# A change to a kernel

A Trainium2 kernel in raw Bass. Each change is traced through the code before it is run; then its result is given, and at the end why.

## The inputs

From the reference program:

~~~python
kernel_name = 'mk_seq_postln_d1_jaxref_r4_6ea376'
~~~

The reference program's inputs, by name, type and shape:

~~~text
L0_attn_x: float32 [1, 4096, 256]
L0_attn_Wqkv_w: float32 [256, 256]
L0_attn_Wqkv_b: float32 [256]
L0_attn_U: float32 [16, 32]
L0_attn_Wo_w: float32 [256, 256]
L0_ffn_w1_w: float32 [1024, 256]
L0_ffn_w1_s: float32 [1024]
L0_ffn_w2_w: float32 [1024, 256]
L0_ffn_w2_s: float32 [1024]
L0_ffn_h1_w: float32 [1024, 1024]
L0_ffn_h1_s: float32 [1024]
L0_ffn_h2_w: float32 [1024, 1024]
L0_ffn_h2_s: float32 [1024]
L0_ffn_w3_w: float32 [256, 1024]
L0_ffn_w3_s: float32 [256]
~~~

## The kernel

This version passes the check below. Parts that the changes do not touch are left out, as marked.

~~~python
import itertools
from contextlib import ExitStack
import numpy as np
import concourse.bass as bass
from concourse import mybir
F32, F32R, BF16, I32 = mybir.dt.float32, mybir.dt.float32r, mybir.dt.bfloat16, mybir.dt.int32
ALU = mybir.AluOpType
ACT = mybir.ActivationFunctionType
AX = mybir.AxisListType
P = 128
N, D, H = 4096, 256, 16
DK = D // H
HALF = DK // 2
NT = N // P
QW = 512
NQ = N // QW
TQ = QW // P
HT = NT // H
KT = N // P
DC = D // P
HID = 1024
HC = HID // P
VW = 32
BL = 4
NBLK = H // BL
KQ = 8
KEYS = KQ * P
QPB = KT // KQ
PAIRS = 2 * KT
NB_ALL = NQ * NBLK
SLOTS = 3
RING = 6
ROUND = 1.5 * 2.0 ** 23
EPS = 1e-5
YS = 2
XB, FB = 3, 4
WCHUNKS = (2 * DC * HID + 2 * HC * HID + HC * D) // QW
SUM_LOW, SUM_HIGH = 1e-26, 1e37
SHIFT = 0.04
WPIECES = [2 * DC * HID // QW, HC * HID // QW, HC * HID // QW, HC * D // QW]
XT, PR, KT_, KG, KN, KM, QT_, QN = "XT", "PR", "KT", "KG", "KN", "KM", "QT", "QN"
BEFORE = [(XT, 0, 0), (PR, 0, 0), (PR, 1, 0), (KT_, 0, 0), (KT_, 1, 0), (XT, 0, 1), (KG, 0, 0), (KG, 1, 0),
          (QT_, 0, 0), (QT_, 1, 0), (PR, 0, 1), (PR, 1, 1), (KN, 0, 0), (QN, 0, 0), (KT_, 0, 1), (KT_, 1, 1),
          (KG, 0, 1), (KG, 1, 1), (KN, 0, 1), (KM, 0, 1), (XT, 0, 2), (PR, 0, 2), (PR, 1, 2)]
VISITS = ((XT, 0, 2), (PR, 0, 4), (PR, 1, 6), (QT_, 0, 12), (QT_, 1, 14), (QN, 0, 17), (KT_, 0, 19), (KT_, 1, 21),
          (KG, 0, 24), (KG, 1, 26), (KN, 0, 29), (KM, 0, 33))
SETUP_AT = {3: (QT_, 0, 1), 5: (QT_, 1, 1), 8: (QN, 0, 1)}
for _g in range(2, NQ):
    for _what, _i, _u in VISITS:
        if (_what, _i, _g) not in BEFORE and (_what != KM or _g % 2):
            assert _u + KT * (_g - 2) not in SETUP_AT
            SETUP_AT[_u + KT * (_g - 2)] = (_what, _i, _g)
AFTER = {(PR, 1, 0): [("keys", 0), ("quantise", 1), ("queries", 0)], (PR, 1, 1): [("keys", 1)],
         (QN, 0, 0): [("quantise", 2)], (PR, 1, 2): [("queries", 1)], (QT_, 1, 1): [("queries", 2)]}
for _g in range(2, NQ):
    AFTER[QT_, 1, _g] = [("keys", _g)]
    if _g > 2:
        AFTER[PR, 1, _g] = [("queries", _g)]
    if _g < NQ - 1:
        AFTER[KG, 1, _g] = [("quantise", _g + 1)]
USE = {_v: _k for _k, _v in enumerate(BEFORE + [SETUP_AT[_u] for _u in sorted(SETUP_AT)])}
assert len(USE) == len(BEFORE) + len(SETUP_AT)
LATE_AT = {7: ((-3, 1), (-1, 1), (7, 3)), 13: ((3, 1), (6, 0), (13, 3)), 19: ((11, 0), (12, 0), (19, 3)),
           23: ((15, 0), (18, 0), (24, 3)), 31: ((21, 0), (23, 2), (31, 3))}
LATE_BLOCKS = range(6, NB_ALL - 1)
LATE = [KT * _b + _u for _b in LATE_BLOCKS for _u in LATE_AT if _b > 6 or _u > 13]
LATE_NUMBER = {_u: _k for _k, _u in enumerate(LATE)}
PLACES = {}
for _b in LATE_BLOCKS:
    for _u, _at in LATE_AT.items():
        if KT * _b + _u not in LATE_NUMBER:
            continue
        for _what, (_v, _place) in zip((0, 1, "sums"), _at):
            PLACES.setdefault((KT * _b + _v, _place), []).append((_what, KT * _b + _u))
ACT_PAIRS = [(_u, _s) for _u in range(NB_ALL * KT) for _s in range(1 if _u in LATE_NUMBER else 2)]
IN_UNIT = {}
for _p, (_u, _s) in enumerate(ACT_PAIRS):
    IN_UNIT.setdefault(_u, []).append(_p)
IN_RING = list(itertools.accumulate((int(_u not in LATE_NUMBER) for _u in range(NB_ALL * KT)), initial=0))
CHECK_UNITS = [KT * _b + _u for _b in range(1, 6) for _u in (3, 5, 10, 11, 13, 18, 20, 22, 23, 25)][:WCHUNKS]
PIECES = 4
PLACED_FROM = 205
FIRST_Y, FIRST_O, FIRST_X, FIRST_W = 6, (9, 12), (18, 21), 24
FIRST_LOAD = KT * (NB_ALL - 1) - 20
ROOT_BITS = 1597463007.0
POW2 = (-1.2068495750427246, 28.587703704833984, 353.92730712890625, 0.006471000611782074, -0.0013276472454890609,
        -1.2902637720108032)
LOG2E = 1.4426950408889634
TO_WHOLE = ROUND + 127.0
class Steps:
    def __init__(self, eng, sem, base=0):
        self.eng, self.sem, self.base, self.n = eng, sem, base, 0
    def did(self, ins):
        ins.then_inc(self.sem, 1)
        self.n += 1
    def settle(self):
        self.eng.wait_ge(self.sem, self.base + self.n)
def postln_block(nc, a, out):
    ctx = ExitStack()
    with ctx:
        def sb(name, shape, dt):
            return ctx.enter_context(nc.sbuf_tensor(name, shape, dt))
        def sem(name):
            return ctx.enter_context(nc.semaphore(name))
        KSD = nc.dram_tensor("KSD", (H, 2 * DK + 1, N), F32).ap()
        QSD = nc.dram_tensor("QSD", (H, 2 * DK + 2, N), F32).ap()
# ... lines 107 to 120 left out
        same = sb("same", [P, QW], F32)
        flag = sb("flag", [1, 2], I32)
        epsc = sb("epsc", [P, 1], F32)
        def scope(*shapes):
            with ExitStack() as life:
                return [life.enter_context(nc.sbuf_tensor(*shape)) for shape in shapes]
        def weight_tiles(life, exact):
            dt, tag = (F32R, "r") if exact else (F32, "f")
            return [life.enter_context(nc.sbuf_tensor(name + tag, shape, dt)) for name, shape in (
                ("w12", [P, 2, DC, HID]), ("wh1", [P, HC, HID]), ("wh2", [P, HC, HID]), ("w3", [P, HC, D]))]
        def mlp_memory(exact, weights):
            dt, tag, parts = (F32R, "r", 2) if exact else (F32, "f", 1)
            xb, yb, qb2, SL, hf, a, b, x1 = scope(
                ("xb" + tag, [P, XB * TQ, D], F32),
                ("yb" + tag, [P, TQ * D], F32),
                ("qb2" + tag, [P, TQ, D], BF16),
                ("SL" + tag, [P, 2, QW], F32),
                ("hf" + tag, [P, FB, QW], F32),
                ("hidden_a" + tag, [P, parts, HC, QW], dt),
                ("hidden_b" + tag, [P, parts, HC, QW], dt), ("x1T" + tag, [P, parts, DC, QW], dt))
            w12, h1, h2, w3 = weights
            return xb, yb, qb2, SL, hf, w12, [h1, h2], w3, [a, b], x1
        mlp = {}
        with ExitStack() as life:
            _, EXP = scope(("below_EXP", [P, (2 * DC + HC) * HID], F32), ("EXP", [P, 8, 2 * QW], F32))
            late_act, late_dve = [EXP[:, k, :] for k in (0, 1)], [EXP[:, k, :] for k in (2, 3)]
            ey, et, ee = [EXP[:, k, :] for k in (4, 5)], EXP[:, 6, :], EXP[:, 7, :]
            weights = weight_tiles(life, True)
            PB, KSL, QSL, V17, accS, Y, LS, rl, first_y, first_x = scope(
                ("PB", [P, RING, 2 * QW], F32),
                ("KSL", [P, 2, 2, KEYS], F32R),
                ("QSL", [P, 2, 2, QW], F32R),
                ("V17", [P, NT, H, DK + 1], F32),
                ("accS", [P, QW], F32),
# ... lines 155 to 176 left out
        PS = ctx.enter_context(nc.psum_tensor("PS", [P, 8, QW], F32))
        ACC, MISC = PS[:, 6, :], PS[:, 7, :]
        MISCB = MISC.bitcast(BF16).rearrange("p (a b) -> p a b", b=P)
        SGNB = PS[:, 4, :].bitcast(BF16).rearrange("p (a b) -> p a b", b=P)
        W = TD[:, 0:1024].rearrange("p (w c d) -> p w c d", w=2, d=D)
        WA = TD[:, 1024:2048].rearrange("p (w c d) -> p w c d", w=2, d=D)
        WB = TP[:, 0:1024].rearrange("p (w c d) -> p w c d", w=2, d=D)
        WSG = TP[:, 1024:1536].bitcast(BF16).rearrange("p (w c d) -> p w c d", w=2, d=D)
# ... lines 185 to 192 left out
        setup_full, setup_read = sem("setup_full"), sem("setup_read")
# ... lines 194 to 204 left out
        stored = sem("stored")
        poly_scores, poly_read, poly_ready, late_free, dve_e = (sem("poly_scores"), sem("poly_read"), sem("poly_ready"),
                                                                sem("late_free"), sem("dve_e"))
        def attempt(tag, rows):
            at = {name: sem(f"{name}_{tag}") for name in (
                "scores_ready", "probs_ready", "probs_free", "acc_saved", "y_ready", "dve_step")}
            for name in ("k_in", "q_in", "y_out"):
                at[name] = [sem(f"{name}{k}_{tag}") for k in range(2)]
            at["rows"] = rows
            return at
        def wait_alone(eng, *waits):
            waits = [(sem, value if isinstance(value, int) else eng.to_reg(value)) for sem, value in waits]
            eng.wait_ge(consts_in, 16)
            for sem, value in waits:
                eng.wait_ge(sem, value)
# ... lines 220 to 242 left out
        def maxima(v, s, m):
            s.did(v.tensor_scalar(m[:, 0, :], m[:, 0, :], 1e-6, None, ALU.max))
            s.settle()
            s.did(v.reciprocal(m[:, 1, :], m[:, 0, :]))
            s.did(v.tensor_scalar(m[:, 2, :], m[:, 0, :], 1.0 / 7.0, None, ALU.mult))
            s.settle()
        block = ctx.enter_context(nc.Block())
        K_DVE_F = {True: 50, False: 25}
        BEGUN = {True: 0, False: 1}
        FIRST_STEPS = 32
        def keys_in(at, n0, q):
            b, k = divmod(q, QPB)
            if at is first:
                return b * 128 + (64 if k < 2 else 128) + 32 * (b // NQ)
            return n0 * (QPB * 32) + (q // 2 + 1) * 64
        def scores_pe(pe, at, n0, pair):
            unit, s = divmod(pair, 2)
            b, kt = divmod(unit, KT)
            q, k = divmod(b * KT + kt, KQ)
            if s == 0 and k == 0:
                pe.wait_ge(at["k_in"][q % 2], keys_in(at, n0, q))
            if s == 0 and kt == 0:
                pe.wait_ge(at["q_in"][b % 2], n0 * 32 + (b // 2 + 1) * 64)
            for e in range(2):
                r = slice(64 * e, 64 * e + at["rows"])
                ins = pe.matmul(PS[:, 2 * (pair % SLOTS) + e, :], KSL[r, q % 2, s, k * P:(k + 1) * P],
                                QSL[r, b % 2, s, :], start=True, stop=True, tile_position=(64 * e, 0))
            ins.then_inc(at["scores_ready"], 1)
        def sums_pe(pe, at, unit, hb):
            kt = unit % KT
            c, u = divmod(kt, HT)
            for i in range(BL):
                h = hb * BL + i
                ins = pe.matmul(ACC[i * VW:i * VW + DK + 1, :], V17[:, HT * h + u, c, :],
                                PB[:, (2 * unit + i // 2) % RING, (i % 2) * QW:(i % 2 + 1) * QW],
                                start=kt == 0, stop=kt == KT - 1, tile_position=(0, i * VW))
            ins.then_inc(at["probs_free"], 1)
        def attend_pe(pe, at, n0, blocks, one):
# ... lines 281 to 292 left out
        def attend_act(act, at, n0, blocks, one):
            for pair in range(2 * blocks * KT):
                act.wait_ge(at["scores_ready"], n0 * PAIRS + (pair + 1 + one))
                if pair >= RING or one:
                    act.wait_ge(at["probs_free"], n0 * KT + (max(0, (pair - RING) // 2 + 1) + one))
                slot = 2 * (pair % SLOTS)
                act.activation(PB[:, pair % RING, :], PS[:, slot:slot + 2, :].rearrange("p a b -> p (a b)"),
                               ACT.Exp).then_inc(at["probs_ready"], 1)
# ... lines 301 to 316 left out
        y_rows = a["y"].rearrange("(n r) (q c) -> n (r q) c", n=NB_ALL, c=H * DK)
        def load_keys(sp, at, q, hb, rows=(0, 1)):
            k = q % QPB
            ks = KSD.rearrange("(s e) r k -> e r s k", e=2)
            for e in rows:
                for r0, r1, to in ((0, 2 * DK, 0), (DK, 2 * DK, 2 * DK)):
                    sp.dma_start(KSL[64 * e + to:64 * e + to + r1 - r0, q % 2, :, :].bitcast(F32),
                                 ks[e, r0:r1, 2 * hb:2 * hb + 2, k * KEYS:(k + 1) * KEYS]).then_inc(at["k_in"][q % 2], 16)
        def load_consts(sp, q, hb, came):
            ks = KSD.rearrange("(s e) r k -> e r s k", e=2)
            for e in range(2):
                sp.dma_start(KSL[64 * e + 3 * DK:64 * e + 3 * DK + 1, q % 2, :, :].bitcast(F32),
                             ks[e, 2 * DK:2 * DK + 1, 2 * hb:2 * hb + 2, 0:KEYS]).then_inc(came, 16)
        def load_queries(sp, at, b, hb, j, came=None):
            qs = QSD.rearrange("(s e) r k -> e r s k", e=2)
            for e in range(2):
                for r0, r1, to in ((0, DK, 0), (0, at["rows"] - DK, DK)):
                    sp.dma_start(QSL[64 * e + to:64 * e + to + r1 - r0, b % 2, :, :].bitcast(F32),
                                 qs[e, r0:r1, 2 * hb:2 * hb + 2, bass.ds(j * QW, QW)]).then_inc(came or at["q_in"][b % 2], 16)
        def attend_sp(sp, at, n0, j0, blocks, one):
            def spill(b):
                sp_wait(at["y_ready"], n0 + (b + 1 + one))
                row = y_rows[bass.ds(n0 + b, 1)].rearrange("a p c -> (a p) c") if one else y_rows[b]
                sp.dma_start(row, Y[:, b % YS, :, :].rearrange("p h f -> p (h f)")).then_inc(at["y_out"][b % YS], 16)
            def sp_wait(semaphore, value):
                if one:
                    wait_alone(sp, (semaphore, value))
                else:
                    sp.wait_ge(semaphore, value)
# ... lines 346 to 359 left out
        BANKS = (7, 0, 1, 2, 3, 4, 5)
# ... lines 361 to 398 left out
        def keys_stored(eng, g):
            if g == 1:
                for k in range(2):
                    eng.wait_ge(k_first[k], 64)
            eng.wait_ge(k_out[g], 64 if g == 1 else 128)
        def stored_before(eng, what, g):
            if what == KG:
                keys_stored(eng, g - 1)
            else:
                eng.wait_ge(q_out[g - 1], 80)
        def setup_act(act, what, i, g):
            use = USE[what, i, g]
            bank = PS[:, bank_number[use], :]
            if what in (XT, KT_, KG, QT_):
# ... lines 413 to 421 left out
                else:
                    hl, high = (khl, k_high) if what == KG else (qhl, q_high)
                    if i == 0 and g:
                        stored_before(act, what, g)
                    act.copy(hl[:, 0, i, :], bank).then_inc(high, 1)
            if what == KG and i == 1:
                act.wait_ge(k_high, 2 * g + 2)
                if g:
                    act.wait_ge(setup_full, USE[KN, 0, g - 1] + 1)
                act.activation(sqk[:, :, :], khl[:, 0, :, :].bitcast(F32), ACT.Abs).then_inc(k_abs, 1)
            if what == QT_ and i == 1:
                act.wait_ge(q_high, 2 * g + 2)
                if g:
                    act.wait_ge(setup_full, USE[QN, 0, g - 1] + 1)
                act.activation(sqq[:, :, :], qhl[:, 0, :, :].bitcast(F32), ACT.Abs).then_inc(q_abs, 1)
        def quantise(v, s, g):
            m = mx[:, g % 2, :, :]
            src = xg[:, g % 2, :, :]
            v.wait_ge(x_in[g % 2], 16 * (g // 2) + 16)
            s.did(v.tensor_reduce(m[:, 0, :], src, AX.X, ALU.max, apply_absolute_value=True))
            s.settle()
            maxima(v, s, m)
# ... lines 444 to 465 left out
        def keys_of(x):
            return x.rearrange("p i c f -> p (i c) f").rearrange("p (h k) f -> p h k f", h=TQ // HT)
# ... lines 468 to 483 left out
        def setup_dve(v, s, what, i, g):
            use = USE[what, i, g]
            bank = PS[:, bank_number[use], :]
            before = use < len(BEFORE)
            if what == XT:
                if before:
# ... lines 490 to 520 left out
            elif what in (KG, QT_):
                hl, high = (khl, k_high) if what == KG else (qhl, q_high)
                v.wait_ge(setup_full, use + 1)
                if i == 0 and g:
                    stored_before(v, what, g)
                    v.wait_ge(k_abs if what == KG else q_abs, g)
# ... lines 527 to 529 left out
                v.tensor_tensor(hl[:, 1, i, :], bank, hl[:, 0, i, :].bitcast(F32), ALU.subtract).then_inc(setup_read, 1)
                if not before and i == 1:
                    sq, there, total = (sqk, k_abs, KN) if what == KG else (sqq, q_abs, QN)
                    if g:
                        v.wait_ge(setup_full, USE[total, 0, g - 1] + 1)
                    v.scalar_tensor_tensor(sq[:, :, :], hl[:, 0, :, :].bitcast(F32), -1.0, hl[:, 0, :, :].bitcast(F32),
                                           ALU.mult, ALU.max).then_inc(there, 1)
            elif what == QN:
                v.wait_ge(setup_full, use + 1)
# ... lines 539 to 541 left out
            elif what == KN:
                v.wait_ge(setup_full, use + 1)
                v.tensor_reduce(kmp[:, 2 * g:2 * g + 2], bank[0:H, :].rearrange("p (u k) -> p u k", u=2), AX.X,
                                ALU.max).then_inc(setup_read, 1)
            elif what == KM:
                v.wait_ge(setup_full, use + 1)
                v.tensor_reduce(kmp[:, H:H + 1], bank[0:H, 0:H], AX.X, ALU.max).then_inc(setup_read, 1)
                v.wait_ge(setup_read, use + 1)
                if g > 1:
# ... lines 551 to 559 left out
        def store_keys(eng, g, p, halves=(0, 1)):
            for half in halves:
                for u in range(2):
                    eng.dma_start(KSD[2 * g + u, (1 - p) * DK:(2 - p) * DK, half * (N // 2):(half + 1) * (N // 2)].rearrange(
                        "f (c k) -> c f k", c=8), khl[:, p, half, u * 256:(u + 1) * 256].bitcast(F32)).then_inc(k_out[g], 16)
        def store_first_keys(eng, p, q):
            for u in range(2):
                eng.dma_start(KSD[2 + u, (1 - p) * DK:(2 - p) * DK, q * KEYS:(q + 1) * KEYS].rearrange(
                    "f (c k) -> c f k", c=4), khl[64 * q:64 * q + 64, p, 0, u * 256:(u + 1) * 256].bitcast(F32)).then_inc(
                        k_first[q], 16)
        def store_setup(sp, what, i, g):
            if what == XT and g + 1 < NQ and g:
                sp.wait_ge(x_used, g)
                load_x(sp, g + 1)
            if what == KG and i == 1:
                sp.wait_ge(setup_read, USE[KG, 1, g] + 1)
                if g == 1:
                    store_first_keys(sp, 1, 0)
                else:
                    for p in range(2):
                        store_keys(sp, g, p)
            if what == QT_ and i == 1:
                sp.wait_ge(setup_read, USE[QT_, 1, g] + 1)
                for p in range(2):
# ... lines 584 to 593 left out
                    return
                sp.wait_ge(consts_ready, b + 1)
                store_consts(sp, b)
        def store_consts(eng, b):
            eng.dma_start(KSD[BL * b:BL * b + BL, 2 * DK:2 * DK + 1, 0:KEYS].rearrange("h a k -> (h a) k"),
                          kcr[BL * b:BL * b + BL, :].bitcast(F32)).then_inc(consts_out[b], 16)
        x_rows = a["x"].rearrange("(t p) d -> p t d", p=P)
        def load_x(sp, g):
            sp.dma_start(xg[:, g % 2, :, :], x_rows[:, g * TQ:(g + 1) * TQ, :]).then_inc(x_in[g % 2], 16)
        def first_scores_pe(pe, at, pair):
            unit, s = ACT_PAIRS[pair]
            b, kt = divmod(unit, KT)
            q, k = divmod(unit, KQ)
            if s == 0 and k == 0:
                pe.wait_ge(at["k_in"][q % 2], keys_in(at, 0, q))
                if q < 2:
                    pe.wait_ge(consts_first[q], 64)
            if unit == 0 and s == 0:
                pe.wait_ge(q_first, 64)
            elif s == 0 and kt == 0:
                pe.wait_ge(at["q_in"][b % 2], (b // 2 + b % 2) * 64)
            for e in range(2):
                r = slice(64 * e, 64 * e + at["rows"])
                ins = pe.matmul(PS[:, 2 * (pair % SLOTS) + e, :], KSL[r, q % 2, s, k * P:(k + 1) * P],
                                QSL[r, b % 2, s, :], start=True, stop=True, tile_position=(64 * e, 0))
            ins.then_inc(at["scores_ready"], 1)
        def late_scores_pe(pe, at, unit, e):
            n = LATE_NUMBER[unit]
            b = unit // KT
            q, k = divmod(unit, KQ)
            pe.wait_ge(at["k_in"][q % 2], keys_in(at, 0, q))
            pe.wait_ge(at["q_in"][b % 2], (b // 2 + b % 2) * 64)
            if n == 0 and e == 0:
                pe.wait_ge(setup_read, len(USE))
            else:
                pe.wait_ge(poly_read, 2 * n + e)
            r = slice(64 * e, 64 * e + at["rows"])
            pe.matmul(MISC, KSL[r, q % 2, 1, k * P:(k + 1) * P], QSL[r, b % 2, 1, :], start=True, stop=True,
                      tile_position=(64 * e, 0)).then_inc(poly_scores, 1)
        def first_sums_pe(pe, at, unit):
            hb, kt = unit // KT // NQ, unit % KT
            c, u = divmod(kt, HT)
            if unit in LATE_NUMBER:
                pe.wait_ge(poly_ready, LATE_NUMBER[unit] + 1)
            pe.wait_ge(at["probs_ready"], IN_UNIT[unit][-1] + 1)
            for i in range(BL):
                h = hb * BL + i
                if unit in LATE_NUMBER:
                    probs = (late_act, late_dve)[i // 2][LATE_NUMBER[unit] % 2]
                else:
                    probs = PB[:, (2 * IN_RING[unit] + i // 2) % RING, :]
                ins = pe.matmul(ACC[i * VW:i * VW + DK + 1, :], V17[:, HT * h + u, c, :],
                                probs[:, (i % 2) * QW:(i % 2 + 1) * QW],
                                start=kt == 0, stop=kt == KT - 1, tile_position=(0, i * VW))
            ins.then_inc(late_free if unit in LATE_NUMBER else at["probs_free"], 1)
        def first_pe(pe, at):
            def place(unit, n):
                for what, late in PLACES.get((unit, n), []):
                    if what == "sums":
                        first_sums_pe(pe, at, late)
                    else:
                        late_scores_pe(pe, at, late, what)
            pe.wait_ge(setup_read, len(BEFORE))
            for pair in range(SLOTS):
                first_scores_pe(pe, at, pair)
            visits = {FIRST_Y: ("Y", 0)}
            for k in range(2):
                visits[FIRST_O[k]], visits[FIRST_X[k]] = ("O", k), ("X", k)
            for unit in range(NB_ALL * KT):
                place(unit, 0)
                for pair in IN_UNIT[unit]:
                    if pair + SLOTS < len(ACT_PAIRS):
                        pe.wait_ge(at["probs_ready"], pair + 1)
                        first_scores_pe(pe, at, pair + SLOTS)
                    if pair == IN_UNIT[unit][0]:
                        place(unit, 1)
                if unit in SETUP_AT:
                    setup_pe(pe, *SETUP_AT[unit])
                n = unit - KT * (NB_ALL - 1)
                if n == FIRST_Y:
                    pe.wait_ge(poly_read, 2 * len(LATE))
                if n in visits:
                    first_chunk_pe(pe, *visits[n], 0)
                if n == FIRST_W:
                    pe.wait_ge(fx1T_split, 2)
                    pe.wait_ge(least_weight, 1)
                    pe.transpose(MISC[0:1, 0:P], sm[:, 5, 1:2], ident[:, :]).then_inc(weights_T, 1)
                place(unit, 2)
                if unit % KT == 0:
                    pe.wait_ge(at["acc_saved"], unit // KT + 1)
                if unit not in LATE_NUMBER:
                    first_sums_pe(pe, at, unit)
                place(unit, 3)
        def first_act(act, at):
            for pair, (unit, s) in enumerate(ACT_PAIRS):
                act.wait_ge(at["scores_ready"], pair + 1)
                if unit in LATE_NUMBER:
                    if LATE_NUMBER[unit] == 0:
                        setup_left(act)
                    if LATE_NUMBER[unit] >= 2:
                        act.wait_ge(late_free, LATE_NUMBER[unit] - 1)
                    probs = late_act[LATE_NUMBER[unit] % 2]
                else:
                    n = 2 * IN_RING[unit] + s
                    if n >= RING:
                        act.wait_ge(at["probs_free"], (n - RING) // 2 + 1)
                    probs = PB[:, n % RING, :]
                slot = 2 * (pair % SLOTS)
                act.activation(probs, PS[:, slot:slot + 2, :].rearrange("p a b -> p (a b)"),
                               ACT.Exp).then_inc(at["probs_ready"], 1)
        def late_head_dve(v, k, e):
            v.wait_ge(poly_scores, 2 * k + e + 1)
            v.tensor_scalar(ey[k % 2][:, e * QW:(e + 1) * QW], MISC, LOG2E, -126.0, ALU.mult, ALU.max).then_inc(poly_read, 1)
        def exponentials_dve(v, s, unit):
            k = LATE_NUMBER[unit]
            y = ey[k % 2]
            if k == 0:
                setup_left(v)
                late_head_dve(v, 0, 0)
            late_head_dve(v, k, 1)
            v.wait_ge(poly_read, 2 * k + 2)
            s.did(v.tensor_scalar(et, y, 127.0, TO_WHOLE, ALU.min, ALU.add))
            s.settle()
            s.did(v.scalar_tensor_tensor(ee, et, TO_WHOLE, y, ALU.subtract, ALU.subtract))
            s.settle()
            s.did(v.scalar_tensor_tensor(y, ee, POW2[0], ee, ALU.add, ALU.mult))
            s.did(v.tensor_scalar(et.bitcast(I32), et.bitcast(I32), 23, None, ALU.logical_shift_left))
            s.settle()
            s.did(v.tensor_scalar(ee, ee, POW2[4], POW2[3], ALU.mult, ALU.add))
            s.did(v.scalar_tensor_tensor(y, y, POW2[1], y, ALU.add, ALU.mult))
            s.settle()
            if k + 1 < len(LATE):
                late_head_dve(v, k + 1, 0)
            s.did(v.scalar_tensor_tensor(y, y, POW2[2], ee, ALU.add, ALU.mult))
            s.settle()
            if k >= 2:
                v.wait_ge(late_free, k - 1)
            v.scalar_tensor_tensor(late_dve[k % 2], y, POW2[5], et, ALU.add, ALU.mult).then_inc(poly_ready, 1)
            v.wait_ge(poly_ready, k + 1)
        def check_dve(v, s, n):
            piece = wp[n % PIECES]
            v.wait_ge(wc_in[n % PIECES], 16 * (n // PIECES + 1))
            s.did(v.tensor_copy(wc16, piece))
            s.settle()
            s.did(v.tensor_tensor(wc[0], piece, wc16, ALU.is_equal))
            s.settle()
            s.did(v.tensor_tensor(same[:, :], same[:, :], wc[0], ALU.mult))
            s.settle()
            v.nop().then_inc(weights_checked, 1)
        def setup_left(eng):
            eng.wait_ge(setup_read, len(USE))
            eng.wait_ge(q_out[NQ - 1], 80)
            eng.wait_ge(k_out[NQ - 1], 128)
            eng.wait_ge(consts_out[NBLK - 1], 16)
        def first_dve(v, s, at):
            e, c, f = Steps(v, dve_e), Steps(v, dve_w), Steps(v, dve_f)
            for unit in range(NB_ALL * KT):
                if unit in SETUP_AT:
                    setup_dve(v, s, *SETUP_AT[unit])
                if unit == CHECK_UNITS[0]:
                    c.did(v.memset(same[:, :], 1.0))
                    c.settle()
                if unit in CHECK_UNITS:
                    check_dve(v, c, CHECK_UNITS.index(unit))
                if unit in LATE_NUMBER:
                    exponentials_dve(v, e, unit)
                n = unit - KT * (NB_ALL - 1)
                if n == 0:
                    check_sums_dve(v)
                    first_chunk_y_dve(v, f, 0)
                if n == FIRST_Y:
                    first_chunk_yT_dve(v, 0)
                for k in range(2):
                    if n == FIRST_O[k]:
                        first_chunk_o_dve(v, f, k, 0)
                    if n == FIRST_X[k]:
                        first_chunk_x_dve(v, f, k, 0)
                if n == FIRST_W:
                    v.wait_ge(weights_T, 1)
                    f.did(v.tensor_reduce(sm[0:1, 6, 1:2], MISC[0:1, 0:P], AX.X, ALU.min))
                    f.settle()
                    v.tensor_scalar(flag[:, 1:2], sm[0:1, 6, 1:2], -1.0, 1.0, ALU.mult, ALU.add).then_inc(exact_ready, 1)
# ... lines 776 to 797 left out
        def first_chunk_sp(sp):
            for s in range(4):
                sp.dma_start(first_y[s * VW:(s + 1) * VW, :].rearrange("p (h f) -> p h f", h=H),
                             y_v[0, s]).then_inc(fy_in, 16)
            for s in range(4):
                sp.dma_start(first_x[s * VW:(s + 1) * VW, :, :], x_v[0, s]).then_inc(fx_in, 16)
        def first_chunk_pe(pe, what, k, r):
# ... lines 805 to 810 left out
            elif what == "O":
# ... lines 812 to 814 left out
                for i in range(2):
                    for c in range(DC):
                        ins = pe.matmul(MISC[:, i * D:(i + 1) * D], qTb[:, (2 * k + i) * DC + c, :], sgn[:, 1, c, :],
                                        start=c == 0, stop=c == DC - 1)
                ins.then_inc(fo_ready, 1)
            else:
# ... lines 821 to 823 left out
                for i in range(TQ):
                    ins = pe.transpose(MISC[:, i * P:(i + 1) * P], yq[:, i, k * P:(k + 1) * P], ident[:, :])
                ins.then_inc(fx1T_ready, 1)
        def first_chunk_y_dve(v, s, r):
            yv = first_y[:, :].rearrange("p (h i f) -> p i h f", h=H, i=TQ)
            v.wait_ge(fy_in, 64 * r + 64)
            s.did(v.tensor_reduce(ma[:, 0, :], yv, AX.XY, ALU.max, apply_absolute_value=True))
            s.settle()
            maxima(v, s, ma)
            for i in range(TQ):
                s.did(v.tensor_scalar(yq[:, i, :].rearrange("p (h f) -> p h f", f=DK), yv[:, i, :, :],
                                      ma[:, 1, i:i + 1], 7.0, ALU.mult, ALU.mult))
            s.settle()
            v.tensor_scalar(first_qb, yq[:, :, :], ROUND, -ROUND, ALU.add, ALU.add).then_inc(fy_ready, 1)
            v.wait_ge(fy_ready, r + 1)
        def first_chunk_yT_dve(v, r):
            v.wait_ge(fyT_ready, r + 1)
            v.tensor_copy(qTb[:, :, :], MISCB[:, 0:8, :]).then_inc(fyT_saved, 1)
        def first_chunk_o_dve(v, s, k, r):
            v.wait_ge(fo_ready, 2 * r + k + 1)
            for i in range(2):
                ins = v.scalar_tensor_tensor(yq[:, 2 * k + i, :], MISC[:, i * D:(i + 1) * D],
                                             ma[:, 2, 2 * k + i:2 * k + i + 1], alpha[:, 1, :], ALU.mult, ALU.mult)
            ins.then_inc(fo_read, 1)
# ... lines 848 to 878 left out
        def first_chunk_x_dve(v, s, k, r):
            v.wait_ge(fx1T_ready, 2 * r + k + 1)
            s.did(v.tensor_copy(first_x1T[:, 0, k, :], MISC))
            s.settle()
            v.tensor_tensor(first_x1T[:, 1, k, :], MISC, first_x1T[:, 0, k, :].bitcast(F32),
                            ALU.subtract).then_inc(fx1T_split, 1)
            v.wait_ge(fx1T_split, 2 * r + k + 1)
        def first_chunk_again_pe(pe):
            for what, k in (("Y", 0), ("O", 0), ("O", 1), ("X", 0), ("X", 1)):
                first_chunk_pe(pe, what, k, 1)
            pe.wait_ge(fx1T_split, 4)
        def first_chunk_again_dve(v):
            s = Steps(v, dve_a)
            first_chunk_y_dve(v, s, 1)
            first_chunk_yT_dve(v, 1)
            for k in range(2):
                first_chunk_o_dve(v, s, k, 1)
            for k in range(2):
                first_chunk_x_dve(v, s, k, 1)
        def block_dve(v, at, b):
            sums = accS[:, :].rearrange("p (b f) -> p b f", f=VW)
            s = Steps(v, at["dve_step"], 2 * b)
            v.wait_ge(at["probs_free"], IN_RING[KT * b + KT])
            late = len([u for u in LATE if u < KT * b + KT])
            if late:
                v.wait_ge(late_free, late)
# ... lines 905 to 922 left out
        def scored(sp, at, q):
            sp.wait_ge(at["scores_ready"], IN_UNIT[KQ * q - 1][-1] + 1)
            n = 2 * len([u for u in LATE if u < KQ * q])
            if n:
                sp.wait_ge(poly_scores, n)
        def first_sp(sp, at):
            for unit in range(NB_ALL * KT):
                if unit - 1 in SETUP_AT:
                    store_setup(sp, *SETUP_AT[unit - 1])
                if unit % KQ == KQ - 2 and unit // KQ + 2 < NB_ALL * QPB:
                    q = unit // KQ + 2
                    b = q // QPB
                    others = b > 0 and b % NQ == 0
                    if q == 2:
                        keys_stored(sp, 1)
                    if others and q % QPB == 0:
                        for g in (2 * (b // NQ), 2 * (b // NQ) + 1):
                            keys_stored(sp, g)
                        sp.wait_ge(consts_out[b // NQ], 16)
                    scored(sp, at, q - 1)
                    load_keys(sp, at, q, b // NQ)
                    if others and q % QPB < 2:
                        load_consts(sp, q, b // NQ, at["k_in"][q % 2])
                if unit == FIRST_LOAD:
# ... lines 947 to 949 left out
                b = unit // KT
                if unit % KT == 17 and b + 1 < NB_ALL:
                    if b + 1 < NQ:
                        sp.wait_ge(q_out[b + 1], 80)
                    load_queries(sp, at, b + 1, (b + 1) // NQ, (b + 1) % NQ)
                if unit % KT == 3 and b > 0:
                    spill_first(sp, at, b - 1)
            spill_first(sp, at, NB_ALL - 1)
        def spill_first(sp, at, b):
            sp.wait_ge(at["y_ready"], b + 1)
            sp.dma_start(y_rows[b % NQ * NBLK + b // NQ], Y[:, b % YS, :, :].rearrange("p h f -> p (h f)")).then_inc(at["y_out"][b % YS], 16)
# ... lines 961 to 994 left out
        def maxima_dve(v):
            v.nop().then_inc(mrow_ready, 1)
            v.nop().then_inc(mrow_out, 1)
            with v.Fori(0, H) as h:
                for t in range(NT):
                    for k in range(2):
                        v.wait_ge(half_ready[k], h * NT + (t + 1))
                        v.tensor_reduce(rowmax[:, t, k:k + 1], halves[k], AX.X, ALU.max).then_inc(half_used[k], 1)
                for k in range(2):
                    v.wait_ge(half_used[k], h * NT + (NT + 1))
                v.tensor_reduce(negmax, rowmax, AX.X, ALU.max, negate=True).then_inc(negmax_ready, 1)
                v.wait_ge(negmaxT_ready, h + 1)
                v.wait_ge(mrow_out, h * 32 + 1)
# ... lines 1008 to 1025 left out
        def weight_piece(exact, n):
            w12, wh, w3 = mlp[exact][5:8]
            tiles = [w12[:, :, :, :].rearrange("p w c n -> p (w c n)"), wh[0][:, :, :].rearrange("p c n -> p (c n)"),
                     wh[1][:, :, :].rearrange("p c n -> p (c n)"), w3[:, :, :].rearrange("p c n -> p (c n)")]
            for k in range(4):
                if n < WPIECES[k]:
                    return tiles[k][:, n * QW:(n + 1) * QW], w_in[exact][k]
                n -= WPIECES[k]
# ... lines 1034 to 1049 left out
            def load_y(g):
                for s in range(4):
                    sp.dma_start(yb[s * VW:(s + 1) * VW, :].rearrange("p (h f) -> p h f", h=H),
                                 y_v[g, s]).then_inc(y_back, 16)
            def load_x(g):
                k = g % XB * TQ
                for s in range(4):
                    sp.dma_start(xb[s * VW:(s + 1) * VW, k:k + TQ, :], x_v[g, s]).then_inc(x_back, 16)
# ... lines 1058 to 1078 left out
        def feed_pe(pe, exact):
            _, _, qb2, _, _, w12, wh, w3, hidden, x1p = mlp[exact]
            NP = 2 if exact else 1
            read = l_read if exact else l_saved
            x1_in = x1_split if exact else x1T_saved
            def part_y(g):
                pe.wait_ge(y_ready, g + 1)
                for i in range(TQ):
                    for c in range(DC):
                        ins = pe.transpose(MISCB[:, i * DC + c, :], qb2[:, i, c * P:(c + 1) * P], identb[:, :])
                ins.then_inc(yT_ready, 1)
            def part_o(g):
                pe.wait_ge(yT_saved, g + 1)
                for i in range(TQ):
                    for c in range(DC):
                        ins = pe.matmul(oproj_bank[:, i, :], qTb[:, i * DC + c, :], sgn[:, 1, c, :],
                                        start=c == 0, stop=c == DC - 1)
                ins.then_inc(o_ready, 1)
            def part_x1(g):
                pe.wait_ge(x1_ready, g + 1)
                for i in range(TQ):
                    for c in range(DC):
                        ins = pe.transpose(x1T_bank[:, c * TQ + i, :], yq[:, i, c * P:(c + 1) * P], ident[:, :])
                ins.then_inc(x1T_ready, 1)
# ... lines 1103 to 1133 left out
            def layer4(g):
                for c in range(HC):
                    pe.wait_ge(l_saved[2], g * HC + c + 1)
                    for i in range(TQ):
                        for r in range(NP):
                            ins = pe.matmul(out_bank[:, i, :], hidden[0][:, r, c, i * P:(i + 1) * P],
                                            w3[:, c, :],
                                            start=c + r == 0, stop=c == HC - 1 and r == NP - 1)
                ins.then_inc(l_ready[3], 1)
            def body(g, more, first):
                def next_y():
                    if not first:
                        pe.wait_ge(l_saved[3], g)
                    part_y(g + 1)
# ... lines 1148 to 1173 left out
            def sqrt(call, slots):
                act.wait_ge(var_ready, call)
                act.activation(rs[:, 0, slots[0]:slots[-1] + 1, :], mv[:, slots[0]:slots[-1] + 1, :, 1], ACT.Sqrt,
                               bias=epsc[:, :]).then_inc(std_ready, 1)
            def part_o(g):
                act.wait_ge(yT_ready, g + 1)
                act.copy(qTb[:, :, :], MISCB[:, 0:8, :]).then_inc(yT_saved, 1)
            def part_x1(g):
                act.wait_ge(x1T_ready, g + 1)
                act.copy(x1_whole.rearrange("p c n -> p (c n)"),
                         x1T_bank.rearrange("p a t -> p (a t)")).then_inc(x1T_saved, 1)
# ... lines 1185 to 1216 left out
        def feed_dve(v, exact):
            xb, yb, qb2, SL, hf, _, _, _, hidden, x1p = mlp[exact]
            def split(sf, whole, parts, ready):
                sf.did(v.tensor_copy(parts[0], whole))
                sf.settle()
                v.tensor_tensor(parts[1], whole, parts[0], ALU.subtract).then_inc(ready, 1)
            def split_x1(sf, g):
                v.wait_ge(x1T_saved, g + 1)
                split(sf, SL[:, :, :], [x1p[:, r, :, :] for r in range(2)], x1_split)
            def split_hidden(sf, g, l):
                for o in range(HC):
                    v.wait_ge(l_read[l], g * HC + o + 1)
                    split(sf, hf[:, o % FB, :], [hidden[l % 2][:, r, o, :] for r in range(2)], l_saved[l])
            def part_y(sf, g):
                yv = yb[:, :].rearrange("p (h i f) -> p i h f", h=H, i=TQ)
                v.wait_ge(y_back, (g + BEGUN[exact]) * 64)
                sf.did(v.tensor_reduce(ma[:, 0, :], yv, AX.XY, ALU.max, apply_absolute_value=True))
                sf.settle()
                maxima(v, sf, ma)
                for i in range(TQ):
                    sf.did(v.tensor_scalar(yq[:, i, :].rearrange("p (h f) -> p h f", f=DK), yv[:, i, :, :],
                                           ma[:, 1, i:i + 1], 7.0, ALU.mult, ALU.mult))
                sf.settle()
                v.tensor_scalar(qb2[:, :, :], yq[:, :, :], ROUND, -ROUND, ALU.add, ALU.add).then_inc(y_ready, 1)
# ... lines 1241 to 1275 left out
            def gate(sf, g):
                for o in range(HC):
                    v.wait_ge(silu_saved, g * HC + o + 1)
                    v.scalar_tensor_tensor(hf[:, o % FB, :] if exact else hidden[0][:, 0, o, :], PS[:, 2 * (o % 2) + 1, :], s12[:, 1, o:o + 1],
                                           SL[:, o % 2, :], ALU.mult, ALU.mult).then_inc((l_read if exact else l_saved)[0], 1)
                    if exact:
                        v.wait_ge(l_read[0], g * HC + o + 1)
                        split(sf, hf[:, o % FB, :], [hidden[0][:, r, o, :] for r in range(2)], l_saved[0])
            def residual(sf, g):
                xg = xb[:, bass.ds(g % XB * TQ, TQ), :]
                v.wait_ge(l_ready[3], g + 1)
                v.tensor_tensor(yq[:, :, :], out_bank, s3[:, :].unsqueeze(1).to_broadcast([P, TQ, D]),
                                ALU.mult).then_inc(l_saved[3], 1)
                v.wait_ge(l_saved[3], g + 1)
                sf.did(v.tensor_tensor(xg, yq[:, :, :], xg, ALU.add))
# ... lines 1291 to 1318 left out
            K = K_DVE_F[exact]
# ... lines 1320 to 1325 left out
        def first_keys(eng, e):
            eng.wait_ge(k_out[0], 128)
            eng.wait_ge(k_first[0], 64)
            load_keys(eng, first, 0, 0, (e,))
            store_first_keys(eng, 1 - e, 1)
            store_keys(eng, 1, 1 - e, (1,))
# ... lines 1332 to 1344 left out
            def mlp_sp(sp, exact):
                for k in range(2):
                    sp.wait_ge(first["y_out"][k], 16 * (NB_ALL // 2))
                sp.wait_ge(attended, 1)
                feed_sp(sp, exact)
            def again_sp(sp):
                for k in range(2):
                    sp.wait_ge(first["y_out"][k], 16 * (NB_ALL // 2))
                maxima_sp(sp)
                sp.wait_ge(again["dve_step"], 2)
                with sp.Fori(0, NQ) as j:
                    attend_sp(sp, again, j * NBLK, j, NBLK, 1)
                for k in range(2):
                    sp.wait_ge(again["y_out"][k], 16 * (NB_ALL // 2) + 1)
                first_chunk_sp(sp)
# ... lines 1360 to 1362 left out
        def _(pool):
# ... lines 1364 to 1382 left out
            for late in (False, True):
                if late:
                    pool.wait_ge(late_free, len(LATE))
                    unit = KT * (NB_ALL - 1)
                for n in range(WCHUNKS):
# ... lines 1388 to 1392 left out
            def mlp_pool(pool, exact):
                pool.wait_ge(attended, 1)
                feed_pool(pool, exact)
            then_mlp(pool, mlp_pool, lambda pool: None)
        @block.tensor
        def _(pe):
# ... lines 1399 to 1421 left out
            def again_pe(pe):
                maxima_pe(pe)
                pe.nop().then_inc(again["scores_ready"], 1)
                pe.nop().then_inc(again["probs_free"], 1)
                with pe.Fori(0, NQ) as j:
                    attend_pe(pe, again, j * NBLK, NBLK, 1)
                first_chunk_again_pe(pe)
            pe.wait_ge(sums_checked, 1)
            pe.transpose(MISC[0:1, 0:P], sm[:, 5, 0:1], ident[:, :]).then_inc(sums_T, 1)
            then_mlp(pe, feed_pe, again_pe)
        @block.scalar
# ... lines 1433 to 1445 left out
            def again_act(act):
                act.nop().then_inc(again["probs_ready"], 1)
                with act.Fori(0, NQ) as j:
                    attend_act(act, again, j * NBLK, NBLK, 1)
            then_mlp(act, feed_act, again_act)
        @block.vector
        def _(v):
# ... lines 1453 to 1498 left out
            v.wait_ge(sums_T, 1)
            v.tensor_reduce(sm[0:1, 6, 0:1], MISC[0:1, 0:P], AX.X, ALU.min).then_inc(sums_checked, 1)
            v.wait_ge(sums_checked, 2)
            v.tensor_scalar(flag[:, 0:1], sm[0:1, 6, 0:1], -1.0, 1.0, ALU.mult, ALU.add).then_inc(flag_ready, 1)
            def mlp_dve(v, exact):
                v.nop().then_inc(attended, 1)
                feed_dve(v, exact)
            def again_dve(v):
                maxima_dve(v)
                for e in range(2):
                    v.memset(KSL[64 * e + 32:64 * e + 64, :, :, :].bitcast(F32), 1.0).then_inc(again["dve_step"], 1)
                v.wait_ge(again["dve_step"], 2)
                v.memset(ACC, 0.0).then_inc(again["acc_saved"], 2)
                v.nop().then_inc(again["y_ready"], 1)
                for k in range(YS):
                    v.nop().then_inc(again["y_out"][k], 1)
                with v.Fori(0, NQ) as j:
                    attend_dve(v, again, j * NBLK, NBLK, 1)
                first_chunk_again_dve(v)
            then_mlp(v, mlp_dve, again_dve)
def kernel(**inputs):
# ... lines 1520 to 1523 left out
    def rot_tables(pos):
        inv = (f(1.0) / f(10000.0) ** (np.arange(HALF, dtype=f) / f(HALF))).astype(f)
        ang = (pos[..., None].astype(f) * inv).astype(f)
        return np.stack([np.cos(ang), np.sin(ang)]).astype(f)
    p = np.arange(P)
    rq = rot_tables(p[:, None] + P * np.arange(NT)[None, :])
    rk = rot_tables(H * (p[:, None, None] + P * np.arange(HT)[None, :, None]) + np.arange(H)[None, None, :])
    def rows(w, n):
        w = np.asarray(w)
        return np.ascontiguousarray(w.T.reshape(n, P, w.shape[0]).transpose(1, 0, 2))
    arrays = {
# ... lines 1535 to 1537 left out
        "UT": np.ascontiguousarray(np.tile(np.asarray(inputs["L0_attn_U"]).T, (1, P // DK))),
# ... lines 1539 to 1546 left out
        "fold": np.tile(np.eye(VW, dtype=f), (P // VW, 1)),
# ... lines 1548 to 1552 left out
    args = {k: nc.dram_tensor(f"in_{k}", v.shape, mybir.dt.from_np(v.dtype), kind="ExternalInput").ap()
            for k, v in arrays.items()}
    args["y"] = nc.dram_tensor("y", (P, N // P * D), F32).ap()
    out = nc.dram_tensor("out", (N, D), F32, kind="ExternalOutput").ap()
# ... lines 1557 to 1560 left out
~~~

## The check

Each version is built for the chip and then run in the instruction-level simulator with its race detector on. The run must end, and the outputs must be finite and agree with the reference within bounds. A version can fail by a data race, a semaphore race, a deadlock, NaN or inf, wrong values, a read of memory that it has not written, or a refusal by the build. The simulator fills memory that was never written with NaN and refuses most reads of bytes that still belong to an earlier tile.

## Change 1, to the kernel above

~~~diff
--- before.py
+++ after.py
@@ -15,6 +15,7 @@
 QW = 512
 NQ = N // QW
 TQ = QW // P
+HQ = QW // 2
 HT = NT // H
 KT = N // P
 DC = D // P
@@ -60,8 +61,9 @@
         AFTER[KG, 1, _g] = [("quantise", _g + 1)]
 USE = {_v: _k for _k, _v in enumerate(BEFORE + [SETUP_AT[_u] for _u in sorted(SETUP_AT)])}
 assert len(USE) == len(BEFORE) + len(SETUP_AT)
-LATE_AT = {7: ((-3, 1), (-1, 1), (7, 3)), 13: ((3, 1), (6, 0), (13, 3)), 19: ((11, 0), (12, 0), (19, 3)),
-           23: ((15, 0), (18, 0), (24, 3)), 31: ((21, 0), (23, 2), (31, 3))}
+LATE_AT = {7: ((-5, 1), (0, 2), (7, 3)), 13: ((3, 1), (6, 0), (13, 3)), 19: ((10, 0), (11, 2), (19, 3)),
+           25: ((18, 3), (19, 1), (25, 3)), 31: ((23, 1), (24, 2), (31, 3))}
+READ_LAST = 19
 LATE_BLOCKS = range(6, NB_ALL - 1)
 LATE = [KT * _b + _u for _b in LATE_BLOCKS for _u in LATE_AT if _b > 6 or _u > 13]
 LATE_NUMBER = {_u: _k for _k, _u in enumerate(LATE)}
@@ -627,9 +629,11 @@
                 pe.wait_ge(setup_read, len(USE))
             else:
                 pe.wait_ge(poly_read, 2 * n + e)
-            r = slice(64 * e, 64 * e + at["rows"])
-            pe.matmul(MISC, KSL[r, q % 2, 1, k * P:(k + 1) * P], QSL[r, b % 2, 1, :], start=True, stop=True,
-                      tile_position=(64 * e, 0)).then_inc(poly_scores, 1)
+            for row in range(2):
+                r = slice(64 * row, 64 * row + at["rows"])
+                ins = pe.matmul(MISC[:, row * HQ:(row + 1) * HQ], KSL[r, q % 2, 1, k * P:(k + 1) * P],
+                                QSL[r, b % 2, 1, e * HQ:(e + 1) * HQ], start=True, stop=True, tile_position=(64 * row, 0))
+            ins.then_inc(poly_scores, 1)
         def first_sums_pe(pe, at, unit):
             hb, kt = unit // KT // NQ, unit % KT
             c, u = divmod(kt, HT)
@@ -701,16 +705,17 @@
                 slot = 2 * (pair % SLOTS)
                 act.activation(probs, PS[:, slot:slot + 2, :].rearrange("p a b -> p (a b)"),
                                ACT.Exp).then_inc(at["probs_ready"], 1)
-        def late_head_dve(v, k, e):
+        def late_half_dve(v, k, e):
             v.wait_ge(poly_scores, 2 * k + e + 1)
-            v.tensor_scalar(ey[k % 2][:, e * QW:(e + 1) * QW], MISC, LOG2E, -126.0, ALU.mult, ALU.max).then_inc(poly_read, 1)
+            v.tensor_scalar(ey[k % 2].rearrange("p (r q) -> p r q", r=2)[:, :, e * HQ:(e + 1) * HQ],
+                            MISC.rearrange("p (r q) -> p r q", r=2), LOG2E, -126.0, ALU.mult, ALU.max).then_inc(poly_read, 1)
         def exponentials_dve(v, s, unit):
             k = LATE_NUMBER[unit]
             y = ey[k % 2]
             if k == 0:
                 setup_left(v)
-                late_head_dve(v, 0, 0)
-            late_head_dve(v, k, 1)
+                late_half_dve(v, 0, 0)
+            late_half_dve(v, k, 1)
             v.wait_ge(poly_read, 2 * k + 2)
             s.did(v.tensor_scalar(et, y, 127.0, TO_WHOLE, ALU.min, ALU.add))
             s.settle()
@@ -722,14 +727,16 @@
             s.did(v.tensor_scalar(ee, ee, POW2[4], POW2[3], ALU.mult, ALU.add))
             s.did(v.scalar_tensor_tensor(y, y, POW2[1], y, ALU.add, ALU.mult))
             s.settle()
-            if k + 1 < len(LATE):
-                late_head_dve(v, k + 1, 0)
+            if k + 1 < len(LATE) and unit % KT != READ_LAST:
+                late_half_dve(v, k + 1, 0)
             s.did(v.scalar_tensor_tensor(y, y, POW2[2], ee, ALU.add, ALU.mult))
             s.settle()
             if k >= 2:
                 v.wait_ge(late_free, k - 1)
             v.scalar_tensor_tensor(late_dve[k % 2], y, POW2[5], et, ALU.add, ALU.mult).then_inc(poly_ready, 1)
             v.wait_ge(poly_ready, k + 1)
+            if k + 1 < len(LATE) and unit % KT == READ_LAST:
+                late_half_dve(v, k + 1, 0)
         def check_dve(v, s, n):
             piece = wp[n % PIECES]
             v.wait_ge(wc_in[n % PIECES], 16 * (n // PIECES + 1))
~~~

### Trace

1. Hunks in order.
 - `HQ = QW // 2` is 256, a new name.
 - `LATE_AT` replaces unit 23 by 25 and moves several score places; `READ_LAST = 19` is new. `LATE`, `PLACES`, `ACT_PAIRS`, `IN_UNIT` and `IN_RING` follow from it.
 - `late_scores_pe`: one 512-column matmul into `MISC` (bank 7) becomes two 256-column matmuls, rows 0 and 64 of the array, with one `poly_scores` increment.
 - `late_head_dve` becomes `late_half_dve`: 3-D views of `ey` and `MISC`, one `poly_read` increment.
 - `exponentials_dve`: the next unit's first half is read mid-way, or at the end for units with `unit % KT == 19`.

2. Counts. KT is 32, NQ 8, NBLK 4, NB_ALL 32, so `LATE_BLOCKS` is 6 to 30. Block 6 keeps 19, 25 and 31; each of the 24 later blocks has five units: 3 + 120 = 123 late units, the same number as before. First late unit: 6*32+19 = 211, with scores at (202, 0) and (203, 2). The largest setup unit is 33+32*5 = 193, so bank 7 is free of setup use by then, and `pe.wait_ge(setup_read, len(USE))` guards it.

3. Layout. Is the data still where `first_sums_pe` expects it? `late_dve[...][:, (i%2)*QW:...]` wants head e in columns e*512. The new PSUM holds row r at columns r*256, for query half e. `ey.rearrange("p (r q) -> p r q", r=2)[:, :, e*HQ:(e+1)*HQ]` is [128, 2, 256], and `MISC.rearrange(..., r=2)` is [128, 2, 256]. For e=1, r=1, the destination is 512+256 to 1023 and the source 256 to 511. Both calls fill all 1024 columns. VectorE reading fp32 PSUM into SBUF is legal. The values come out right by layout.

4. Accumulate bits. Does the second `start=True` damage the first matmul's columns? The Trainium skill's PSUM page states that `first_mm` clears bits over the whole bank, not data. Neither group accumulates further, so the first half's data stays. `first_chunk_pe` also starts two column groups in `MISC`. No value fault here.

5. Deadlock question for the new order. For late k, PE e=0 waits `poly_read` 2k and e=1 waits 2k+1.
 - First unit, k=0: PE writes e=0 at 202, then blocks at (203, 2) for `poly_read` 1. DVE reaches 211 and reads it in `late_half_dve(v, 0, 0)`; printed work between 203 and 211 on DVE needs nothing from PE past 203 (setup ends at 193, check units stay in blocks 1 to 5). PE then writes e=1 and DVE reads `late_half_dve(v, 0, 1)`.
 - Unit 19 to 25: (18, 3) waits both halves of 19, the last of which DVE reads at the start of `exponentials_dve`. At the end DVE reads half 0 of 25, from (18, 3), before PE's sums at (19, 3). (19, 1) waits that read, which needs `late_free` k-1, that is the sums of unit k-2, unit 7 at (7, 3), earlier.
 - But PE at (19, 1) waits for the end of exponentials(19), while sums at (19, 3) come after it; exponentials(19) waits nothing at (19, 3). No cycle.
 - Unit 25 to 31: (23, 1) waits half 1 of 25, read at the start of 25; that needs (19, 1), earlier. (24, 2) waits the middle read in 25. No cycle.
 - Unit 31 to the next 7: -5 is unit 27, place 1, after both halves of 31 are read; that needs (24, 2). (0, 2) needs the middle read in 31, and comes before `pe.wait_ge(at["acc_saved"], ...)`.
 The last late unit is in block 30, unit 31, where `k + 1 < len(LATE)` is false, so no orphan read. `FIRST_Y` waits `2 * len(LATE)`, matched. Where `block_dve` is called is left out; its waits concern sums already issued by the end of a block.

6. Key and query buffers. Is the earlier or wider read covered? Both row groups are now read by e=0, but `keys_in` covers all 64 increments of both rows and `q_in` likewise. Place -5 (unit 27) needs the next block's key slot 0, loaded by `first_sp` at unit 22 of the block after `scored(q-1)` for units below 24: late 7, 13 and 19 scored by (11, 2). Queries are loaded at unit 17, before 27. Overwriting key slot q-2 waits on `poly_scores` 2 per late unit below 8(q-1), so late unit 25 or 31 (q%4 = 3) is done before the slot is reloaded. `ins.then_inc(poly_scores, 1)` sits on the second matmul; the Trainium skill states matmuls complete in program order, so one increment covers both.

7. `ey` and `et` reuse. The end-of-unit read writes `ey[(k+1) % 2]`, whose last reader is exponentials(k-1), ended by `v.wait_ge(poly_ready, k + 1)` of that earlier unit. In the middle form the same wait holds. Closed.

8. The pair of matmuls. The lines are
 `ins = pe.matmul(MISC[:, row * HQ:(row + 1) * HQ], ... tile_position=(64 * row, 0))` for row 0 then row 1, with nothing between. Does anything keep them apart? Row 0 uses array rows from 0, row 1 from 64: two different row tiles. The output of each is all 128 partitions of bank 7, columns 0 to 255 and 256 to 511. So both write every quadrant of the same 2 KiB bank. The Trainium skill's TensorE page has tiles with different row groups running concurrently, starting about 4 ns apart. Its PSUM page says different row tiles cannot access the same PSUM bank at the same time, that software must order them, and that such writes at 4 or more fp32 columns per matmul raise the collision error. Disjoint columns do not help, since the conflict is by bank and quadrant.

9. Compare with other pairs, to see whether this is new. `first_scores_pe` issues the same two row tiles, but to `2 * (pair % SLOTS) + e`, different banks. The old late matmul issued one row tile at a time, and the second waited `poly_read`, 2n+1, which DVE raises only after the first finished. `first_sums_pe` puts four matmuls in `ACC`, but with `tile_position=(0, i * VW)`: column tiles in separate quadrants. So the change removes the only separation between the two row tiles in bank 7. In-order completion does not separate them, since they stream simultaneously. The first occurrence is unit 211, e=0, at (202, 0).

10. Finding. Counts, layout, buffers and wait cycles close. The unordered writes of one bank by two row tiles remain, on every late unit; the first pair is met at PE unit 202, before any output depends on it. A PSUM bank conflict reported as a race is the forecast. The doubt is whether the detector models row-tile concurrency; if it does not, the version would pass.

Verdict before the run: it fails with a data race (chance of passing: 27 in 100).

### Result

The version failed with a data race.

~~~text
PsumBankConflict: PSUM bank conflict (core 0): PE WRITE(PS) and the earlier PE WRITE(PS) both use PSUM bank 7, partitions 0-31, and nothing orders them: the earlier instruction is PE instruction #1945 and engine PE is only synchronized with PE instructions through #1930. PSUM collision: two Tensor Engine matmuls from different row tiles (stationary operands at SBUF partitions 0 and 64, tiling mode 64x128) write the same PSUM bank quadrant (partitions 0-127 and 0-127) without ordering. The PE array runs different row tiles of one tiling mode concurrently; on trn2 this is NRT error 1004 (PSUM_COLLISION) at 4 or more fp32 columns per matmul and silently wrong sums at 1-2 columns.
Prior Instruction I-4925 :  PE Matmult wait:S[setup_read]>=92 out=[dt.float32@PS_set+3584:[[4096, 128], [1, 256]]] in=[dt.float32r@QSL_set+512:[[2048, 49], [1, 256]], dt.float32r@KSL_set+1408:[[4096, 49], [1, 128]]] start_tensor_calc=True stop_tensor_calc=True tile_size=(64, 128) tile_position=(0, 0) 
Current Instruction I-4926 :  PE Matmult out=[dt.float32@PS_set+3840:[[4096, 128], [1, 256]]] in=[dt.float32r@QSL_set+131584:[[2048, 49], [1, 256]], dt.float32r@KSL_set+263552:[[4096, 49], [1, 128]]] start_tensor_calc=True stop_tensor_calc=True tile_size=(64, 128) tile_position=(64, 0)  update:S[poly_scores]++1
~~~

## Trying a fix

Step 8 found this fault. I-4925 and I-4926 are the row 0 and row 1 matmuls of `late_scores_pe` for unit 211, e = 0, writing the two 256-column halves of bank 7. The missing order is row 1 after row 0's completion; a dedicated semaphore leaves every `poly_scores` count unchanged.

~~~diff
--- before.py
+++ after.py
@@ -206,4 +206,5 @@
         wc_in, dve_w, weights_checked = [sem(f"wc_in{k}") for k in range(PIECES)], sem("dve_w"), sem("weights_checked")
         stored = sem("stored")
+        late_row = sem("late_row")
         poly_scores, poly_read, poly_ready, late_free, dve_e = (sem("poly_scores"), sem("poly_read"), sem("poly_ready"),
                                                                 sem("late_free"), sem("dve_e"))
@@ -634,4 +635,7 @@
                 ins = pe.matmul(MISC[:, row * HQ:(row + 1) * HQ], KSL[r, q % 2, 1, k * P:(k + 1) * P],
                                 QSL[r, b % 2, 1, e * HQ:(e + 1) * HQ], start=True, stop=True, tile_position=(64 * row, 0))
+                if row == 0:
+                    ins.then_inc(late_row, 1)
+                    pe.wait_ge(late_row, 2 * n + e + 1)
             ins.then_inc(poly_scores, 1)
         def first_sums_pe(pe, at, unit):
~~~

Row 0 raises `late_row` on completion, and PE waits for count 2n + e + 1 before row 1 writes bank 7. The next call's row 0 already waits for `poly_read`, which follows row 1. PE waits only for its own issued matmul, so no cycle arises, and only PE increments the semaphore. The risks are one more semaphore among those left out, and a hidden fault in the moved places, though their counts and buffer waits close in the printed code. Chance of passing: 86 in 100.

The patched version passed the check.

The run confirms that `late_row` orders row 1 after row 0 within each call, and the moved places passed in the simulator; the patched version was not run on a chip. The patch cures the fault. It gives up the overlap of the two row tiles but keeps the new layout, places and end-of-unit read. The printed slices show no spare bank: scores use 0 to 5, `ACC` 6 and `MISC` 7.

## Why change 1 failed

The Trainium skill's PSUM page gives the deciding rule: software must order writes by different row tiles of one tiling mode to one bank × quadrant, whichever columns they use. Before the change each late call issued one row tile, and the next call's `poly_read` wait kept the two apart.

A run of the failing version on a chip would be expected to fail too: the page measured error 1004 for such writes at 4 or more fp32 columns per matmul, and these have 256. This kernel on a chip is not run.

The trace in hindsight. The forecast for change 1 was right. Step 8 decided it, with step 9 showing that the old `poly_read` wait had kept the two row tiles apart. The result settles step 10's doubt: the checker does model concurrent row tiles. The patched version keeps the new `LATE_AT`, the split by query halves and the end-of-unit read, so its pass supports steps 3 and 5 to 7 on layout, deadlock and buffer reuse, in the simulator only. Step 5 leaves the left-out call of `block_dve` open, as it says.

To carry over. When a change splits a matmul into parts with different row tile positions in one tiling mode, check that the parts write different PSUM banks or quadrants, or that a wait or an explicit drain orders them; disjoint columns of one bank are not enough.
